# A change to a kernel

A Trainium2 kernel in raw Bass. Each change is traced through the code before it is run; then its result is given, and at the end why.

## The inputs

The reference program's inputs, by name, type and shape:

~~~text
L0_attn_hidden_states: float32 [8, 256, 256]
L0_attn_Wq: float32 [2048, 256]
L0_attn_Wk: float32 [512, 256]
L0_attn_Wv: float32 [512, 256]
L0_attn_Wo: float32 [256, 2048]
L0_attn_bo: float32 [256]
L0_ffn_Wg: float32 [8, 256, 256]
L0_ffn_Wu: float32 [8, 256, 256]
L0_ffn_Wd: float32 [8, 256, 256]
L0_ffn_Ga: float32 [2, 256, 64]
L0_ffn_Gb: float32 [2, 64, 256]
L0_ffn_Ua: float32 [2, 256, 64]
L0_ffn_Ub: float32 [2, 64, 256]
L0_ffn_Da: float32 [2, 256, 64]
L0_ffn_Db: float32 [2, 64, 256]
L0_ffn_Wr: float32 [256, 8]
L0_ffn_temperature: float32 [1]
L1_attn_Wq: float32 [256, 192]
L1_attn_Wk: float32 [256, 192]
L1_attn_Wv: float32 [256, 384]
L1_attn_Wa: float32 [256, 6]
L1_attn_Wb: float32 [256, 6]
L1_attn_Wg: float32 [256, 384]
L1_attn_Wo: float32 [384, 256]
L1_attn_conv_wq: float32 [192, 4]
L1_attn_conv_wk: float32 [192, 4]
L1_attn_conv_wv: float32 [384, 4]
L1_attn_A_log: float32 [6]
L1_attn_dt_bias: float32 [6]
L1_attn_norm_weight: float32 [64]
L1_ffn_gate_W: float32 [6, 256]
L1_ffn_W1: float32 [6, 256, 176]
L1_ffn_b1: float32 [6, 176]
L1_ffn_W2: float32 [6, 176, 256]
L1_ffn_b2: float32 [6, 256]
~~~

## The kernel

This version passes the check below. Parts that the changes do not touch are left out, as marked.

~~~python
import math
from contextlib import ExitStack
import concourse.bass as bass
from concourse import mybir
from concourse.alu_op_type import AluOpType as ALU
ACT = mybir.ActivationFunctionType
F32 = mybir.dt.float32
BF16 = mybir.dt.bfloat16
F32R = mybir.dt.float32r
I32 = mybir.dt.int32
AX_X = mybir.AxisListType.X
P = 128
BATCH, SEQ, HID = 8, 256, 256
# ... lines 14 to 24 left out
        def sb(name, shape, dt=F32):
            return ctx.enter_context(nc.sbuf_tensor(name, shape, dt))
# ... lines 27 to 69 left out
        def sb(name, shape, dt=F32):
            return ctx.enter_context(nc.sbuf_tensor("ln_" + name, shape, dt))
# ... lines 72 to 76 left out
        self.xnT = [first_xnT]
# ... lines 78 to 94 left out
    def root(self, act, S):
        nc = self.nc
        nc.scalar.preload_act_table_set("natural_log_exp_and_others")
        act.wait_ge(S["ln_var_ready"], 1)
        nc.scalar.activation(self.lnv[:], self.veps[:], ACT.Ln).then_inc(S["ln_root_ready"], 1)
        act.wait_ge(S["ln_root_ready"], 1)
        nc.scalar.activation(self.r0[:], self.lnv[:], ACT.Exp, scale=-0.5).then_inc(S["ln_root_ready"], 1)
# ... lines 102 to 133 left out
def attention(nc, r, ahead, next_weights, hidden, w_q, w_k, w_v, w_o, b_o):
    with ExitStack() as ctx:
        def sb(name, shape, dt=F32):
            return ctx.enter_context(nc.sbuf_tensor("a_" + name, shape, dt))
        def sem(name):
            return ctx.enter_context(nc.semaphore("a_" + name))
        ps = ctx.enter_context(nc.psum_tensor("a_ps", [P, 8, 512], F32))
# ... lines 141 to 146 left out
        wo = next_weights.raw[:, 1].rearrange("p e c f -> p (e c f)").rearrange("p (h n) -> p h n", n=HID)
# ... lines 148 to 165 left out
        scores_ready, max_ready, exp_ready, probs_ready = [
            sem(s) for s in ("scores_ready", "max_ready", "exp_ready", "probs_ready")]
# ... lines 168 to 176 left out
        with nc.sbuf_tensor("a_raw", [P, len(BLOCKS_AT), DC, WCOLS], F32) as raw, nc.Block() as block:
# ... lines 178 to 381 left out
                    def queries(h):
                        if h > BETWEEN:
                            pe.wait_ge(out_taken, min(GROUP_TILES, h - BETWEEN + 2))
                        project(KV_JOBS + h, h * HD)
                    def scores(h):
                        pe.wait_ge(proj_taken, KV_JOBS + h + 1)
                        for b in range(GROUP_BATCHES):
                            if h >= 1:
                                pe.wait_ge(exp_ready, 2 * (h - 1) + b + 1)
                            q, k = qT[:, h % 2, :], kT[:, h // REP, :]
                            diagonals = ps[:, SC[b], 0:4 * P].rearrange("p (s k) -> p s k", k=P)[:, 0:3:2, :]
                            nc.tensor.matmul(diagonals, r.ident_bf[:], r.causal_bf[:], start=True, stop=False,
                                             skip_group_check=True)
                            nc.tensor.matmul(ps[:, SC[b], 0:P], q[:, chunk(b, 0)], k[:, chunk(b, 0)],
                                             start=False, stop=True, skip_group_check=True)
                            nc.tensor.matmul(ps[:, SC[b], P:QW], q[:, chunk(b, 1)],
                                             k[:, 2 * b * P:(2 * b + 2) * P], start=False, stop=True,
                                             skip_group_check=True).then_inc(scores_ready, 1)
# ... lines 400 to 460 left out
NE, FE, RANK, NLORA = 8, 256, 64, 2
# ... lines 462 to 466 left out
class GateUpWeights:
    def __init__(self, nc, ctx, Wg, Wu):
        self.sources = (Wg, Wu)
        self.raw = ctx.enter_context(nc.sbuf_tensor("gate_up_raw", [P, 2, NE, DC, FE], F32))
# ... lines 471 to 474 left out
def experts(nc, r, ahead, gate_up_weights, Wd, Ga, Gb, Ua, Ub, Da, Db, Wr, temperature):
    with ExitStack() as ctx:
        def sb(name, shape, dt=F32):
            return ctx.enter_context(nc.sbuf_tensor("b_" + name, shape, dt))
        def sem(name):
            return ctx.enter_context(nc.semaphore("b_" + name))
        ps = ctx.enter_context(nc.psum_tensor("b_ps", [P, 8, 512], F32))
# ... lines 482 to 491 left out
        silu, product = [
            raw[:, 0].rearrange("p e c f -> p (e c f)")[:, k * FC * GROUP:(k + 1) * FC * GROUP].rearrange(
                "p (m t) -> p m t", t=GROUP) for k in range(2)]
        TE = [P, GROUP_TILES, NE]
        z, zone, ez, dist, zw, fb = [sb(s, TE) for s in ("z", "zone", "ez", "dist", "zw", "fb")]
        eq, key, first, second, rest, raw_w = [sb(s, TE) for s in ("eq", "key", "first", "second", "rest", "raw_w")]
# ... lines 498 to 584 left out
        wd = before_rounds.enter_context(nc.sbuf_tensor("b_wd", [P, NE, FC, HID], F32))
# ... lines 586 to 838 left out
DH, DK, DV = 6, 32, 64
KEYS, VALS = DH * DK, DH * DV
TAPS = 4
SUB = 16
BLOCKS = P // SUB
HALVES = SEQ // P
UNITS = DH * HALVES
# ... lines 846 to 854 stand in the diff
    NAMES = "ln_chained ln_var_ready ln_r0_ready ln_xn_ready ln_turned ln_copied ln_summed"
    def __init__(self, nc, ctx):
        def sb(name, shape):
            return ctx.enter_context(nc.sbuf_tensor("all_" + name, shape, F32))
# ... lines 859 to 866 left out
        self.xnT = sb("xnT", [P, DC, TOKENS])
# ... lines 868 to 902 left out
    def root(self, act, part, first, end):
        nc = self.nc
        act.wait_ge(self.var_ready, part + 1)
        nc.scalar.activation(self.lnv[:, first:end], self.veps[:, first:end], ACT.Ln).then_inc(self.r0_ready, 1)
        act.wait_ge(self.r0_ready, 2 * part + 1)
        nc.scalar.activation(self.r0[:, first:end], self.lnv[:, first:end], ACT.Exp, scale=-0.5
                             ).then_inc(self.r0_ready, 1)
# ... lines 910 to 935 left out
EARLY_TILES = 3 * GROUP_TILES
# ... lines 937 to 948 left out
def at(name, b, v):
    return b * PER_BATCH[name] + v
def delta(nc, r, n, w_q, w_k, w_v, w_a, w_b, w_g, w_o, conv_q, conv_k, conv_v, a_log, dt_bias, norm_weight):
    with ExitStack() as ctx:
        def sb(name, shape, dt=F32):
            return ctx.enter_context(nc.sbuf_tensor("c_" + name, shape, dt))
        def sem(name):
            return ctx.enter_context(nc.semaphore("c_" + name))
        ps = ctx.enter_context(nc.psum_tensor("c_ps", [P, 8, 512], F32))
        win = sb("win", [P, DC, 2 * KEYS + VALS])
        wgate = sb("wgate", [P, DC, VALS])
        wab = sb("wab", [P, DC, 2 * DH])
        wo = sb("wo", [P, VALS // P, HID])
        taps = sb("taps", [P, len(JOBS), TAPS])
# ... lines 963 to 968 stand in the diff
        head_ones = sb("head_ones", [P, P])
        own = sb("own", [P, DH, DV])
        ident2 = sb("ident2", [P, HALVES, P])
        urep = sb("urep", [P, SUB, UNITS, SUB])
        inv = sb("inv", [P, UNITS, SUB + 1])
        xnT = n.xnT
# ... lines 975 to 978 left out
        chan = sb("chan", [P, len(JOBS), SEQ])
        square = sb("square", [P, QK_JOBS, SEQ])
        a_all = sb("a_all", [P, DH, SEQ])
        kq = sb("kq", [P, 2, 2, SEQ])
        g_all = sb("g_all", [P, 2, P])
        gates_loaded, loaded, masks = [sem(x) for x in ("gates_loaded", "loaded", "masks")]
        S = {x: sem(x) for x in PER_BATCH}
        def load_weights(sp):
            def row(a, m):
                return a.rearrange("(a n) -> a n", a=1).to_broadcast([P, m])
            for dst, src in ((wab[:, :, 0:DH], w_a.rearrange("(c p) n -> p c n", p=P)),
# ... lines 990 to 1000 stand in the diff
                     (normw[0:DV, :], norm_weight.rearrange("(v a) -> v a", a=1)),
                     (normw[DV:P, :], norm_weight.rearrange("(v a) -> v a", a=1))]
            for dst, src in loads:
                sp.dma_start(dst, src).then_inc(loaded, 16)
            assert len(loads) == LOADS
# ... lines 1006 to 1016 stand in the diff
                                    pattern=[[-DK, P // DK], [0, DK]], channel_multiplier=1).then_inc(masks, 1)
            pool.wait_ge(masks, 2)
            nc.gpsimd.affine_select(out=blocks[:], in_=blocks[:], compare_op=ALU.is_ge, fill=0.0, base=SUB - 1,
                                    pattern=[[SUB, BLOCKS]], channel_multiplier=-1)
            nc.gpsimd.affine_select(out=head_ones[:], in_=head_ones[:], compare_op=ALU.is_ge, fill=0.0,
                                    base=DK - 1, pattern=[[DK, P // DK], [0, DK]],
                                    channel_multiplier=-1).then_inc(masks, 1)
# ... lines 1024 to 1030 stand in the diff
                 ).then_inc(signal, 16)
    for h in range(DH):
        rows = slice((h % 4) * DK, (h % 4 + 1) * DK)
        cols = slice(h * P, (h + 1) * P)
        sp.dma_start(g_all[rows, h // 4, :], g_dram[batch, cols].to_broadcast([DK, P])).then_inc(signal, 16)
SPREADS = 16 * (1 + DH)
class Channels:
    def __init__(self, nc, S, ps, banks, win, taps, chan, square, xnT):
        self.nc, self.S, self.ps, self.banks = nc, S, ps, banks
        self.win, self.taps, self.chan, self.square, self.xnT = win, taps, chan, square, xnT
# ... lines 1041 to 1045 left out
    def job(self, pe, b, j):
        nc, S = self.nc, self.S
        col, m = JOBS[j]
        if self.banks[j // 2] in self.banks[0:j // 2]:
            pe.wait_ge(S["conv_step"], at("conv_step", b, (TAPS - 1) * 2 * (self.banks.index(self.banks[j // 2]) + 1)))
        for c in range(DC):
            mm = nc.tensor.matmul(self.place(j), self.win[:, c, col:col + m], self.xnT[:, c, b * SEQ:(b + 1) * SEQ],
                                  start=(c == 0), stop=(c == DC - 1))
        mm.then_inc(S["job_ready"], 1)
    def tap(self, act, b, j):
        m = JOBS[j][1]
        act.wait_ge(self.S["job_ready"], at("job_ready", b, self.through(j)))
        self.nc.scalar.activation(self.chan[0:m, j, :], self.place(j), ACT.Copy,
                                  scale=self.taps[0:m, j, TAPS - 1:TAPS]).then_inc(self.S["tap_ready"], 1)
# ... lines 1060 to 1069 left out
    def silu(self, act, b, j):
        m = JOBS[j][1]
        act.wait_ge(self.S["conv_step"], at("conv_step", b, (TAPS - 1) * (j + 1)))
        self.nc.scalar.activation(self.chan[0:m, j, :], self.chan[0:m, j, :], ACT.Silu
                                  ).then_inc(self.S["silu_done"], 1)
    def squares(self, pool, b, j):
        m = JOBS[j][1]
# ... lines 1077 to 1083 stand in the diff
    blocks, even_neg, odd_neg, off_blocks, head_ones, own, ident2, urep, inv = consts
    with ExitStack() as ctx:
        def sb(name, shape, dt=F32):
            return ctx.enter_context(nc.sbuf_tensor("cd_" + name, shape, dt))
# ... lines 1088 to 1097 left out
        ab_ready, a_pre, exps_ready, a_in, a_ready, aT_ready, chained, scanned, stored, rate = [
# ... lines 1099 to 1105 stand in the diff
                load_weights(sp)
                sp.wait_ge(scanned, BATCH + 1)
                sp.dma_start(a_dram.rearrange("b (h t) -> h b t", h=DH),
                             aT[:].rearrange("h (b k) p -> h b (k p)", b=BATCH)).then_inc(stored, 16)
# ... lines 1110 to 1114 left out
            def _(act):
# ... lines 1116 to 1124 left out
                act.wait_ge(a_pre, 1)
# ... lines 1126 to 1139 stand in the diff
                make_masks(pool)
                pool.wait_ge(loaded, 16 * LOADS)
                nc.gpsimd.tensor_tensor(wo[:].rearrange("p c n -> p (c n)"), wo[:].rearrange("p c n -> p (c n)"),
# ... lines 1143 to 1146 left out
            def _(pe):
                pe.wait_ge(gates_loaded, 16 * GATE_LOADS)
                for g in range(GROUPS):
# ... lines 1150 to 1157 left out
                    if g + 2 < GROUPS:
# ... lines 1159 to 1172 stand in the diff
                def link(ins):
# ... lines 1174 to 1227 left out
                dve.wait_ge(scanned, BATCH)
                nc.vector.memset(aT[:, :, 0:1], 0.0).then_inc(scanned, 1)
                for q in range(CONVS // 2, CONVS):
# ... lines 1231 to 1237 stand in the diff
            return ctx.enter_context(nc.sbuf_tensor("cb_" + name, shape, dt))
        WIDE = DV + DK
        SET = VALS + WIDE
        WIDES = (DH - 1) * WIDE
        rnorm = sb("rnorm", [P, QK_JOBS, SEQ])
# ... lines 1243 to 1250 left out
        aq = sb("aq", [P, 2, UNITS, 2, P])
# ... lines 1252 to 1260 left out
        ms = sb("ms", [P, HALVES, DH, 1])
        oT = r.first_xnT[:].rearrange("p c t -> p (c t)")[:, 0:HALVES * VALS].rearrange(
# ... lines 1263 to 1269 stand in the diff
        LAST = BATCH - 1
        channels = Channels(nc, S, ps, JOB_BANKS, win, taps, chan, square, xnT)
        def head_cols(h):
            return slice(h * DV, (h + 1) * DV)
        def half_cols(k):
            return slice(k * P, (k + 1) * P)
        def rights(s):
            if s:
# ... lines 1278 to 1292 stand in the diff
            eng.tensor_tensor(
# ... lines 1294 to 1298 left out
        def run(b, f, *args):
            if 0 <= b < BATCH:
                f(b, *args)
        def inside(b):
            return 0 <= b < BATCH
        with nc.Block() as block:
            @block.sync
            def _(sp):
                for c in range(1, BATCH):
                    m = c - 1
                    sp.wait_ge(S["e_ready"], at("e_ready", m, DH))
                    sp.wait_ge(S["kqg_ready"], at("kqg_ready", m, 2))
                    spread_decays(nc, sp, a_dram, g_dram, a_all, g_all, slice(c, c + 1), S["a_spread"])
# ... lines 1312 to 1320 stand in the diff
                    if m >= 2:
                        pool.wait_ge(S["o_ready"], at("o_ready", m - 2, 2))
                    for hs in range(2):
                        nc.gpsimd.tensor_tensor(kqg[:, m % 2, hs], kq[:, hs, :, P:SEQ],
                                                g_all[:, hs:hs + 1, :].to_broadcast([P, 2, P]), ALU.mult
                                                ).then_inc(S["kqg_ready"], 1)
# ... lines 1327 to 1338 left out
                def inverses(m):
                    pool.wait_ge(S["inv_step"], at("inv_step", m, 2 * (SUB - 1)))
                    if m >= 1:
                        pool.wait_ge(S["y_ready"], at("y_ready", m - 1, 2))
# ... lines 1343 to 1350 stand in the diff
            def _(dve):
                def scan(m, h):
# ... lines 1353 to 1361 left out
                def keys_by_token(m):
                    dve.wait_ge(S["klast_ready"], at("klast_ready", m, 1))
                    dve.wait_ge(S["kg_ready"], at("kg_ready", m, 2))
                    nc.vector.tensor_tensor(ktok[:, m % 2], ps[:, K_BANK, 0:KEYS].rearrange("p (h k) -> p h k", h=DH),
# ... lines 1366 to 1371 stand in the diff
                        nc.vector.scalar_tensor_tensor(aq[:, m % 2, h * HALVES + k], src,
                                                       beta[:, m * HALVES + k, h:h + 1],
                                                       E[:, h, k:k + 1, :].to_broadcast([P, 2, P]),
                                                       ALU.mult, ALU.mult).then_inc(S["aq_ready"], 1)
# ... lines 1376 to 1461 left out
                def convolve(c, first, to):
                    for q in range(first, to):
# ... lines 1464 to 1471 stand in the diff
                        n.normalise(dve, r.x, 0, n.RING)
                    if d == LAST:
# ... lines 1474 to 1494 stand in the diff
                    run(m, column_product, 1)
# ... lines 1496 to 1532 left out
                    run(m, column_sum, 10)
                    run(s, keep_state)
# ... lines 1535 to 1559 stand in the diff
                        n.sum_batches(dve, 2)
            @block.scalar
            def _(act):
                def gate_silu(m, k):
                    act.wait_ge(S["gates_ready"], at("gates_ready", m, k + 1))
                    if m >= 2:
                        act.wait_ge(S["gated"], at("gated", m - 2, 1))
# ... lines 1567 to 1582 stand in the diff
                def values_by_token(m, k):
                    act.wait_ge(S["vT_ready"], at("vT_ready", m, k + 1))
                    if k == 0:
                        nc.scalar.copy(right[:, m % 2, 0, 0:VALS], ps[:, V_BANKS[0], 0:VALS]
                                       ).then_inc(S["v_ready"], 1)
# ... lines 1588 to 1636 left out
                def root(d):
                    act.wait_ge(S["eps_added"], at("eps_added", d, 1))
                    nc.scalar.activation(ms[:], ms[:], ACT.Ln).then_inc(S["root_ready"], 1)
                    act.wait_ge(S["root_ready"], at("root_ready", d, 1))
                    nc.scalar.activation(ms[:], ms[:], ACT.Exp, scale=-0.5).then_inc(S["root_ready"], 1)
                def copy_oT(d, half):
# ... lines 1643 to 1656 stand in the diff
                            channels.tap(act, c, j)
                    for q in range(PAIRS + 1):
                        run(s, copy_n, q)
                    if d == LAST:
# ... lines 1661 to 1727 stand in the diff
                        pe.wait_ge(S["n_copied"], at("n_copied", m - 1, 7))
                    rows = KEYS - P
# ... lines 1730 to 1742 left out
                def turn_low(m, p):
# ... lines 1744 to 1746 left out
                    for u in range(2 * HALVES):
                        mm = nc.tensor.transpose(ps[:, L_BANKS[p], u * P:(u + 1) * P],
# ... lines 1749 to 1780 stand in the diff
                        pe.wait_ge(S["n_copied"], at("n_copied", b, PAIRS + p + 1))
                    for k in range(2 * HALVES):
# ... lines 1783 to 1786 left out
                                              start=True, stop=True)
# ... lines 1788 to 1801 stand in the diff
                        pe.wait_ge(S["y_copied"], at("y_copied", b, s + 1))
                        pe.wait_ge(S["n_copied"], at("n_copied", b, PAIRS))
# ... lines 1804 to 1827 left out
                def outputs(b, half):
                    if not half and b + 1 < BATCH:
                        pe.wait_ge(S["v_ready"], at("v_ready", b + 1, 1))
                    if half:
                        for hs, cols in HEAD_SETS:
                            nc.tensor.matmul(ps[:, O_BANKS[1], cols], kqg[:, b % 2, hs, 1, :], state[:, cols],
                                             start=(hs == 0), stop=False, skip_group_check=True)
# ... lines 1835 to 1846 stand in the diff
                                                 of[:, c * P:(c + 1) * P], r.ident[:])
                    mm.then_inc(S["oT_ready"], 1)
# ... lines 1849 to 1875 stand in the diff
# ... lines 1876 to 1878 left out
                    if d == LAST:
# ... lines 1880 to 1915 stand in the diff
# ... lines 1916 to 1923 left out
def routed(nc, r, n, packed, w_gate, out):
    with ExitStack() as ctx:
        def sb(name, shape, dt=F32):
            return ctx.enter_context(nc.sbuf_tensor("d_" + name, shape, dt))
        def sem(name):
            return ctx.enter_context(nc.semaphore("d_" + name))
        ps = ctx.enter_context(nc.psum_tensor("d_ps", [P, 8, 512], F32))
        HIDDEN, OUT = (0, 1, 2, 3), (4, 5)
        gate_w = sb("gate_w", [P, DC, EXPERTS])
        xnT, sums = n.xnT, n.sums
        BE = [1, BATCH, EXPERTS]
        rank_of, index_of = sb("rank_of", [1, 1, EXPERTS]), sb("index_of", [1, 1, EXPERTS])
        prob, eq, key, picked, rest, part = [sb(x, BE) for x in ("prob", "eq", "key", "picked", "rest", "part")]
# ... lines 1937 to 1947 left out
        S = {x: sem(x) for x in names}
# ... lines 1949 to 2154 left out
~~~

## The check

Each version is built for the chip and then run in the instruction-level simulator with its race detector on. The run must end, and the outputs must be finite and agree with the reference within bounds. A version can fail by a data race, a semaphore race, a deadlock, NaN or inf, wrong values, a read of memory that it has not written, or a refusal by the build. The simulator fills memory that was never written with NaN and refuses most reads of bytes that still belong to an earlier tile.

## Change 1, to the kernel above

~~~diff
--- before.py
+++ after.py
@@ -846,9 +846,8 @@
 SET0 = 4 * DV
 GATES = VALS + 2 * DH
 RMS_EPS = 1e-5
-JOBS = ((0, P), (KEYS, P), (P, KEYS - P), (KEYS + P, KEYS - P),
-        (2 * KEYS, P), (2 * KEYS + P, P), (2 * KEYS + 2 * P, P))
-QK_JOBS = 4
+JOBS = tuple((j * P, P) for j in range((2 * KEYS + VALS) // P))
+QK_JOBS = 2 * KEYS // P
 ATANH_TERMS = 8
 class NormAll:
     RING = 8
@@ -963,6 +962,7 @@
         dtb = sb("dtb", [P, 1, DH])
         neg_rate = sb("neg_rate", [P, 1, DH])
         normw = sb("normw", [P, 1])
+        qk_scale = sb("qk_scale", [P, 1])
         blocks = sb("blocks", [P, BLOCKS])
         even_neg, odd_neg = sb("even_neg", [P, 1]), sb("odd_neg", [P, 1])
         off_blocks = sb("off_blocks", [P, 1, P])
@@ -990,11 +990,13 @@
                              (wab[:, :, DH:], w_b.rearrange("(c p) n -> p c n", p=P)),
                              (dtb[:, 0, :], row(dt_bias, DH)), (neg_rate[:, 0, :], row(a_log, DH))):
                 sp.dma_start(dst, src).then_inc(gates_loaded, 16)
-            loads = [(win[:, :, 0:KEYS], w_q.rearrange("(c p) n -> p c n", p=P)),
-                     (win[:, :, KEYS:2 * KEYS], w_k.rearrange("(c p) n -> p c n", p=P)),
+            loads = [(win[:, :, 0:P], w_q[:, 0:P].rearrange("(c p) n -> p c n", p=P)),
+                     (win[:, :, P:2 * P], w_k[:, 0:P].rearrange("(c p) n -> p c n", p=P)),
+                     (win[:, :, 2 * P:P + KEYS], w_q[:, P:KEYS].rearrange("(c p) n -> p c n", p=P)),
+                     (win[:, :, P + KEYS:2 * KEYS], w_k[:, P:KEYS].rearrange("(c p) n -> p c n", p=P)),
                      (win[:, :, 2 * KEYS:], w_v.rearrange("(c p) n -> p c n", p=P)),
                      (taps[:, 0, :], conv_q[0:P, :]), (taps[:, 1, :], conv_k[0:P, :]),
-                     (taps[0:KEYS - P, 2, :], conv_q[P:KEYS, :]), (taps[0:KEYS - P, 3, :], conv_k[P:KEYS, :]),
+                     (taps[0:KEYS - P, 2, :], conv_q[P:KEYS, :]), (taps[KEYS - P:P, 2, :], conv_k[P:KEYS, :]),
                      (taps[:, QK_JOBS:, :], conv_v.rearrange("(j p) n -> p j n", p=P)),
                      (wgate[:], w_g.rearrange("(c p) n -> p c n", p=P)),
                      (wo[:], w_o.rearrange("(c p) n -> p c n", p=P)),
@@ -1006,11 +1008,14 @@
         def make_masks(pool):
             nc.gpsimd.memset(blocks[:], 1.0)
             nc.gpsimd.memset(head_ones[:], 1.0)
+            nc.gpsimd.memset(qk_scale[:], 1.0)
             nc.gpsimd.memset(kq[:], 0.0)
             nc.gpsimd.memset(g_all[:], 0.0)
             nc.gpsimd.memset(state[:], 0.0)
             nc.gpsimd.memset(inv[:, :, 0:1], 1.0).then_inc(masks, 1)
             pool.wait_ge(masks, 1)
+            nc.gpsimd.affine_select(out=qk_scale[:], in_=qk_scale[:], compare_op=ALU.is_ge, fill=float(DK),
+                                    base=P - KEYS, pattern=[[0, 1]], channel_multiplier=1)
             nc.gpsimd.affine_select(out=blocks[:], in_=blocks[:], compare_op=ALU.is_ge, fill=0.0, base=0,
                                     pattern=[[-SUB, BLOCKS]], channel_multiplier=1)
             nc.gpsimd.affine_select(out=head_ones[:], in_=head_ones[:], compare_op=ALU.is_ge, fill=0.0, base=0,
@@ -1024,7 +1029,7 @@
         decays(nc, r, n, ps, S, win, wo, normw, taps, chan, square, a_all, g_all, xnT, wab, dtb, neg_rate, beta, a_dram,
                g_dram, gates_loaded, loaded, masks, load_weights, make_masks,
                (blocks, even_neg, odd_neg, off_blocks, head_ones, own, ident2, urep, inv))
-        batches(nc, r, n, ps, S, win, wgate, wo, taps, blocks, even_neg, odd_neg, off_blocks, head_ones, own,
+        batches(nc, r, n, ps, S, win, wgate, wo, taps, qk_scale, blocks, even_neg, odd_neg, off_blocks, head_ones, own,
                 ident2, urep, inv, xnT, beta, a_dram, g_dram, state, chan, square, kq, a_all, g_all)
 def spread_decays(nc, sp, a_dram, g_dram, a_all, g_all, batch, signal):
     sp.dma_start(a_all[:].rearrange("p h t -> p (h t)"), a_dram[batch].to_broadcast([P, DH * SEQ])
@@ -1077,7 +1082,7 @@
         pool.wait_ge(self.S["silu_done"], at("silu_done", b, j + 1))
         self.nc.gpsimd.tensor_tensor(self.square[0:m, j, :], self.chan[0:m, j, :], self.chan[0:m, j, :], ALU.mult
                                      ).then_inc(self.S["square_ready"], 1)
-LOADS, GATE_LOADS = 12, 4
+LOADS, GATE_LOADS = 14, 4
 CONVS = len(JOBS) * (TAPS - 1)
 def decays(nc, r, n, ps, S, win, wo, normw, taps, chan, square, a_all, g_all, xnT, wab, dtb, neg_rate, beta_all, a_dram,
            g_dram, gates_loaded, loaded, masks, load_weights, make_masks, consts):
@@ -1099,7 +1104,7 @@
             sem(x) for x in ("ab_ready", "a_pre", "exps_ready", "a_in", "a_ready", "aT_ready", "chained", "scanned",
                              "stored", "rate")]
         AB, ROWS = 4, (0, 1, 2, 3)
-        first = Channels(nc, S, ps, (5, 6, 7, 5), win, taps, chan, square, xnT)
+        first = Channels(nc, S, ps, (5, 6, 7), win, taps, chan, square, xnT)
         with nc.Block() as block:
             @block.sync
             def _(sp):
@@ -1126,14 +1131,11 @@
                 nc.scalar.activation(u[:], u[:], ACT.Exp, scale=-1.0).then_inc(exps_ready, 1)
                 nc.scalar.activation(beta_all[:], ab[:, :, DH:], ACT.Exp, scale=-1.0).then_inc(exps_ready, 1)
                 act.wait_ge(loaded, 16 * LOADS)
-                for j in range(len(JOBS) - 1):
+                for j in range(len(JOBS)):
                     first.tap(act, 0, j)
                 act.wait_ge(a_in, 1)
                 nc.scalar.activation(decay[:], poly[:], ACT.Exp).then_inc(a_ready, 1)
-                first.silu(act, 0, 0)
-                first.silu(act, 0, 1)
-                first.tap(act, 0, len(JOBS) - 1)
-                for j in range(2, len(JOBS)):
+                for j in range(len(JOBS)):
                     first.silu(act, 0, j)
             @block.gpsimd
             def _(pool):
@@ -1159,14 +1161,13 @@
                         n.turn(pe, ps, r.ident, g + 2)
                 mm.then_inc(ab_ready, 1)
                 pe.wait_ge(loaded, 16 * LOADS)
-                for j in range(len(JOBS) - 1):
+                for j in range(len(JOBS)):
                     first.job(pe, 0, j)
                 pe.wait_ge(a_ready, 1)
                 for t in range(TILES):
                     col = (t % GROUP_TILES) * P
                     mm = nc.tensor.transpose(ps[0:DH, ROWS[t // GROUP_TILES], col:col + P], decay[:, t, :], r.ident[:])
                 mm.then_inc(aT_ready, 1)
-                first.job(pe, 0, len(JOBS) - 1)
             @block.vector
             def _(dve):
                 done = [0]
@@ -1231,7 +1232,7 @@
                     first.conv(dve, 0, q)
         end_of_round(nc, [gates_loaded, loaded, masks, ab_ready, a_pre, exps_ready, a_in, a_ready, aT_ready, chained, scanned,
                           stored, rate] + list(n.sems))
-def batches(nc, r, n, ps, S, win, wgate, wo, taps, blocks, even_neg, odd_neg, off_blocks, head_ones, own,
+def batches(nc, r, n, ps, S, win, wgate, wo, taps, qk_scale, blocks, even_neg, odd_neg, off_blocks, head_ones, own,
             ident2, urep, inv, xnT, beta, a_dram, g_dram, state, chan, square, kq, a_all, g_all):
     with ExitStack() as ctx:
         def sb(name, shape, dt=F32):
@@ -1263,7 +1264,7 @@
             "p (k c t) -> p k c t", k=HALVES, t=P)
         n.start = 0
         NORM_BANKS, N_BANKS, SCORE_BANKS, K_BANK, V_BANKS = (0, 1), (2, 3, 4), (0, 1), 2, (3, 4)
-        L_BANKS, SET_BANKS, O_BANKS, JOB_BANKS, GATE_BANKS = (0, 1, 2), (5, 6), (3, 5), (7, 7, 4, 0), (1, 2)
+        L_BANKS, SET_BANKS, O_BANKS, JOB_BANKS, GATE_BANKS = (0, 1, 2), (5, 6), (3, 5), (7, 7, 4), (2, 6)
         PAIRS = DH // 2
         TURNED_BANKS, DONE_BANK = (5, 6), 7
         STEPS = 4
@@ -1278,15 +1279,18 @@
                 return [(h, 1, slice(h * WIDE, (h + 1) * WIDE)) for h in range(DH - 1)]
             return [(h, 0, head_cols(h)) for h in range(DH)] + [(DH - 1, 1, slice(VALS, SET))]
         WIDTHS = (SET, WIDES)
+        HALF_ROWS = (slice(0, P // 2), slice(P // 2, P))
         HEAD_SETS = ((0, slice(0, SET0)), (1, slice(SET0, VALS)))
         def wides(t):
             return t[:, 0:WIDES].rearrange("p (h w) -> p h w", w=WIDE)
-        def normalise_channels(engine, eng, b, j, sem_name):
-            m = JOBS[j][1]
+        REST = KEYS - P
+        QUERIES, KEYS_AT = ((0, 0, P, 0, 1), (2, 0, REST, 1, 1)), ((1, 0, P, 0, 0), (2, REST, P, 1, 0))
+        def normalise_channels(engine, eng, b, part, sem_name):
+            j, first, end, hs, kind = part
             engine.wait_ge(S["rnorm_ready"], at("rnorm_ready", b, j + 1))
             if b >= 1:
                 engine.wait_ge(S["kT_ready"], at("kT_ready", b - 1, 1))
-            eng.tensor_tensor(kq[0:m, j // 2, 1 - j % 2, :], chan[0:m, j, :], rnorm[0:m, j, :],
+            eng.tensor_tensor(kq[0:end - first, hs, kind, :], chan[first:end, j, :], rnorm[first:end, j, :],
                               ALU.mult).then_inc(S[sem_name], 1)
         def spread_inverse(eng, p, sem_name):
             us = slice(p * 2 * HALVES, (p + 1) * 2 * HALVES)
@@ -1312,9 +1316,10 @@
                 sp.wait_ge(S["a_spread"], at("a_spread", BATCH, 0))
             @block.gpsimd
             def _(pool):
-                def kept_keys(m):
-                    for j in (0, 2):
-                        normalise_channels(pool, nc.gpsimd, m, j, "kq_pool")
+                def queries(m):
+                    for part in QUERIES:
+                        normalise_channels(pool, nc.gpsimd, m, part, "kq_pool")
+                def decayed_keys(m):
                     pool.wait_ge(S["kq_pool"], at("kq_pool", m, 2))
                     pool.wait_ge(S["kq_vector"], at("kq_vector", m, 2))
                     pool.wait_ge(S["a_spread"], at("a_spread", m + 1, 0))
@@ -1343,8 +1348,9 @@
                     for p in range(1, PAIRS):
                         spread_inverse(nc.gpsimd, p, "td_pool")
                 for t in range(BATCH + 2):
-                    run(t, kept_keys)
+                    run(t, queries)
                     run(t - 2, gated_outputs)
+                    run(t, decayed_keys)
                     run(t + 1, all_squares)
                     run(t, inverses)
             @block.vector
@@ -1366,6 +1372,7 @@
                                             klast[:].to_broadcast([P, DH, DK]), ALU.mult
                                             ).then_inc(S["ktok_ready"], 1)
                 def products(m, h):
+                    dve.wait_ge(S["e_ready"], at("e_ready", m, h + 1))
                     dve.wait_ge(S["scores_ready"], at("scores_ready", m, h + 1))
                     for k in range(HALVES):
                         src = ps[:, SCORE_BANKS[h % 2], k * 2 * P:(k + 1) * 2 * P].rearrange("p (c t) -> p c t", c=2)
@@ -1464,8 +1471,11 @@
                         channels.conv(dve, c, q)
                 for t in range(BATCH + 2):
                     c, m, s, d = t + 1, t, t - 1, t - 2
-                    for h in range(DH):
-                        run(m, scan, h)
+                    for part in KEYS_AT:
+                        if inside(m):
+                            normalise_channels(dve, nc.vector, m, part, "kq_vector")
+                    run(m, scan, 0)
+                    run(m, scan, 1)
                     if s == LAST:
                         n.statistics(dve, r.x, 0, 0, EARLY_TILES)
                         n.newton(dve, 0, 0, EARLY_TILES)
@@ -1474,21 +1484,21 @@
                         n.normalise(dve, r.x, n.RING, EARLY_TILES)
                         n.sum_batches(dve, 0)
                         n.sum_batches(dve, 1)
-                    run(m, last_decays)
-                    for j in (1, 3):
-                        if inside(m):
-                            normalise_channels(dve, nc.vector, m, j, "kq_vector")
                     run(m, products, 0)
                     run(c, convolve, 0, 1)
                     run(m, products, 1)
-                    run(c, convolve, 1, 3)
+                    run(c, convolve, 1, 2)
+                    run(m, scan, 2)
+                    run(m, scan, 3)
                     run(m, products, 2)
-                    run(c, convolve, 3, 4)
+                    run(c, convolve, 2, 4)
                     run(m, products, 3)
-                    run(c, convolve, 4, 5)
+                    run(m, scan, 4)
+                    run(m, scan, 5)
                     run(m, products, 4)
-                    run(c, convolve, 5, 6)
+                    run(c, convolve, 4, 6)
                     run(m, products, 5)
+                    run(m, last_decays)
                     run(m, fold_even)
                     run(m, fold_odd)
                     run(m, shuffles)
@@ -1535,25 +1545,23 @@
                     run(m, column_product, 11)
                     run(c, convolve, 13, 14)
                     run(m, column_sum, 11)
-                    run(c, convolve, 14, 15)
                     run(m, column_product, 12)
                     run(s, second_values)
                     run(m, column_sum, 12)
                     run(s, mean_square, 0)
                     run(m, column_product, 13)
+                    run(c, convolve, 14, 15)
+                    run(m, column_sum, 13)
                     run(c, convolve, 15, 16)
-                    run(m, column_sum, 13)
-                    run(c, convolve, 16, 17)
                     run(m, column_product, 14)
-                    run(c, convolve, 17, 18)
-                    run(m, column_sum, 14)
-                    run(c, convolve, 18, 19)
-                    run(m, column_product, 15)
                     run(d, add_out, 0)
                     run(d, add_out, 1)
+                    run(m, column_sum, 14)
+                    run(c, convolve, 16, 17)
+                    run(m, column_product, 15)
                     run(s, mean_square, 1)
                     run(m, column_sum, 15)
-                    run(c, convolve, 19, 21)
+                    run(c, convolve, 17, 18)
                     run(m, first_inverse)
                     run(s, add_epsilon)
                     if d == LAST:
@@ -1567,16 +1575,19 @@
                     nc.scalar.activation(gate[:, m % 2, k].rearrange("p h v -> p (h v)"),
                                          ps[:, GATE_BANKS[k], 0:VALS], ACT.Silu).then_inc(S["gate_taken"], 1)
                 def norm_ln(m, j):
-                    rows = JOBS[j][1]
-                    act.wait_ge(S["norms_ready"], at("norms_ready", m, 2 * (j // 2) + 2))
-                    nc.scalar.activation(rnorm[0:rows, j, :],
-                                         ps[0:rows, NORM_BANKS[j // 2], (j % 2) * SEQ:(j % 2 + 1) * SEQ],
-                                         ACT.Ln, scale=float(DK) if j % 2 == 0 else 1.0).then_inc(S["ln_ready"], 1)
+                    act.wait_ge(S["norms_ready"], at("norms_ready", m, min(2 * (j // 2) + 2, QK_JOBS)))
+                    nc.scalar.activation(rnorm[:, j, :],
+                                         ps[:, NORM_BANKS[j // 2], (j % 2) * SEQ:(j % 2 + 1) * SEQ],
+                                         ACT.Ln, scale=(float(DK), 1.0, qk_scale[:])[j]).then_inc(S["ln_ready"], 1)
                 def norm_exp(m, j):
-                    rows = JOBS[j][1]
                     act.wait_ge(S["ln_ready"], at("ln_ready", m, j + 1))
-                    nc.scalar.activation(rnorm[0:rows, j, :], rnorm[0:rows, j, :], ACT.Exp, scale=-0.5
+                    nc.scalar.activation(rnorm[:, j, :], rnorm[:, j, :], ACT.Exp, scale=-0.5
                                          ).then_inc(S["rnorm_ready"], 1)
+                def norm_roots(m):
+                    for j in range(QK_JOBS):
+                        norm_ln(m, j)
+                    for j in range(QK_JOBS):
+                        norm_exp(m, j)
                 def channels_free(c):
                     act.wait_ge(S["kq_pool"], at("kq_pool", c - 1, 2))
                     act.wait_ge(S["kq_vector"], at("kq_vector", c - 1, 2))
@@ -1643,14 +1654,13 @@
                     act.wait_ge(S["oT_ready"], at("oT_ready", d, half + 1))
                     nc.scalar.copy(oT[:, half].rearrange("p c t -> p (c t)"), ps[:, TURNED_BANKS[half], 0:VALS]
                                    ).then_inc(S["oT_copied"], 1)
+                nc.scalar.preload_act_table_set("natural_log_exp_and_others")
+                norm_roots(0)
                 for t in range(BATCH + 2):
                     c, m, s, d = t + 1, t, t - 1, t - 2
-                    nc.scalar.preload_act_table_set("natural_log_exp_and_others")
-                    run(d, root)
-                    for j in range(QK_JOBS):
-                        run(m, norm_ln, j)
-                    for j in range(QK_JOBS):
-                        run(m, norm_exp, j)
+                    if s == LAST:
+                        nc.scalar.preload_act_table_set("natural_log_exp_and_others")
+                        n.root(act, 0, 0, EARLY_TILES)
                     run(c, channels_free)
                     for j in (0, 1):
                         if inside(c):
@@ -1661,67 +1671,67 @@
                         n.copy(act, ps, 0)
                     run(d, copy_oT, 0)
                     run(d, copy_oT, 1)
-                    if s == LAST:
-                        n.root(act, 0, 0, EARLY_TILES)
                     if d == LAST:
                         n.copy(act, ps, 1)
                         n.copy(act, ps, 2)
                     for q in range(PAIRS + 1, 3 * PAIRS):
                         run(s, copy_n, q)
                     run(s, copy_y, 0)
-                    for j in (2, 3):
-                        if inside(c):
-                            channels.tap(act, c, j)
+                    if inside(c):
+                        channels.tap(act, c, 2)
                     run(s, copy_y, 1)
+                    if inside(c):
+                        channels.silu(act, c, 0)
+                        channels.silu(act, c, 1)
                     run(m, second_keys)
                     run(m, values_by_token, 0)
                     run(m, values_by_token, 1)
                     if inside(c):
-                        channels.silu(act, c, 0)
-                        channels.silu(act, c, 1)
+                        channels.tap(act, c, 3)
+                        channels.silu(act, c, 2)
                         channels.tap(act, c, 4)
                         channels.tap(act, c, 5)
                     run(s, solved_keys)
                     run(s, copy_wkT)
                     run(s, squares, 0)
                     run(s, save_output, 0)
-                    if inside(c):
-                        channels.tap(act, c, 6)
-                        channels.silu(act, c, 2)
-                        channels.silu(act, c, 3)
+                    if inside(m):
+                        nc.scalar.preload_act_table_set("natural_log_exp_and_others")
+                    run(c, norm_roots)
                     run(s, squares, 1)
                     run(s, save_output, 1)
+                    run(s, root)
+                    run(m, gate_silu, 0)
+                    run(m, gate_silu, 1)
                     if inside(c):
-                        channels.silu(act, c, 4)
-                    run(m, gate_silu, 0)
-                    if inside(c):
-                        channels.silu(act, c, 5)
-                        channels.silu(act, c, 6)
-                    run(m, gate_silu, 1)
+                        for j in range(QK_JOBS, len(JOBS)):
+                            channels.silu(act, c, j)
             @block.tensor
             def _(pe):
                 def norms(m, j):
-                    rows = JOBS[j][1]
                     pe.wait_ge(S["square_ready"], at("square_ready", m, j + 1))
-                    if j == 0:
-                        pe.wait_ge(S["conv_step"], at("conv_step", m, CONVS))
-                    if j == 2 and m >= 1:
-                        pe.wait_ge(S["gate_taken"], at("gate_taken", m - 1, 1))
-                    nc.tensor.matmul(ps[0:rows, NORM_BANKS[j // 2], (j % 2) * SEQ:(j % 2 + 1) * SEQ],
-                                     head_ones[0:rows, 0:rows], square[0:rows, j, :], start=True, stop=True
+                    if m >= 1:
+                        pe.wait_ge(S["l_ready"], at("l_ready", m - 1, j // 2 + 1))
+                    nc.tensor.matmul(ps[:, NORM_BANKS[j // 2], (j % 2) * SEQ:(j % 2 + 1) * SEQ],
+                                     head_ones[:], square[:, j, :], start=True, stop=True
                                      ).then_inc(S["norms_ready"], 1)
-                def scores(m, h):
-                    rows = slice((h % 4) * DK, (h % 4 + 1) * DK)
-                    if h == 0:
+                def all_norms(m):
+                    for j in range(QK_JOBS):
+                        norms(m, j)
+                def scores(m, first):
+                    if first == 0:
                         pe.wait_ge(S["kq_pool"], at("kq_pool", m, 2))
                         pe.wait_ge(S["kq_vector"], at("kq_vector", m, 2))
-                    if h >= 2:
-                        pe.wait_ge(S["aq_ready"], at("aq_ready", m, HALVES * (h - 1)))
+                    else:
+                        pe.wait_ge(S["aq_ready"], at("aq_ready", m, HALVES * first))
                     for k in range(HALVES):
-                        mm = nc.tensor.matmul(ps[:, SCORE_BANKS[h % 2], k * 2 * P:(k + 1) * 2 * P],
-                                              kq[rows, h // 4, 0, half_cols(k)], kq[rows, h // 4, :, half_cols(k)],
-                                              start=True, stop=True)
-                    mm.then_inc(S["scores_ready"], 1)
+                        for h in (first, first + 1):
+                            rows = slice((h % 4) * DK, (h % 4 + 1) * DK)
+                            mm = nc.tensor.matmul(ps[:, SCORE_BANKS[h % 2], k * 2 * P:(k + 1) * 2 * P],
+                                                  kq[rows, h // 4, 0, half_cols(k)],
+                                                  kq[rows, h // 4, :, half_cols(k)], start=True, stop=True)
+                            if k == HALVES - 1:
+                                mm.then_inc(S["scores_ready"], 1)
                 def turn_keys(m):
                     pe.wait_ge(S["kqg_ready"], at("kqg_ready", m, 2))
                     if m >= 1:
@@ -1749,32 +1759,31 @@
                                                  aq[:, m % 2, p * 2 * HALVES + u, 0, :], r.ident[:])
                     mm.then_inc(S["lT_ready"], 1)
                 def gates(m, k):
-                    pe.wait_ge(S["l_ready"], at("l_ready", m, k + 2))
+                    pe.wait_ge(S["l_ready"], at("l_ready", m, PAIRS))
                     tokens = slice(m * SEQ + k * P, m * SEQ + (k + 1) * P)
                     for c in range(DC):
                         mm = nc.tensor.matmul(ps[:, GATE_BANKS[k], 0:VALS], xnT[:, c, tokens], wgate[:, c, :],
                                               start=(c == 0), stop=(c == DC - 1))
                     mm.then_inc(S["gates_ready"], 1)
                 def job(c, j):
-                    m = c - 1
+                    if j == 0:
+                        pe.wait_ge(S["conv_step"], at("conv_step", c - 1, (TAPS - 1) * 4))
                     if j == 0 and c >= 4:
                         pe.wait_ge(S["out_added"], at("out_added", c - 4, 2))
                     if j == 4:
-                        pe.wait_ge(S["v_ready"], at("v_ready", m, 3))
-                    if j == 6:
-                        pe.wait_ge(S["l_ready"], at("l_ready", m, 1))
+                        pe.wait_ge(S["v_ready"], at("v_ready", c - 1, 3))
                     channels.job(pe, c, j)
                 def n_product(b, q):
                     kind, p = divmod(q, PAIRS)
                     if q == 0:
                         pe.wait_ge(S["td_vector"], at("td_vector", b, 1))
-                        pe.wait_ge(S["gate_taken"], at("gate_taken", b, 2))
+                        pe.wait_ge(S["gate_taken"], at("gate_taken", b, 1))
                     elif kind == 0:
                         pe.wait_ge(S["td_pool"], at("td_pool", b, p))
                     if q == 1 and b >= 1:
                         pe.wait_ge(S["saved"], at("saved", b - 1, 1))
                     if q == 2 and b + 1 < BATCH:
-                        pe.wait_ge(S["conv_step"], at("conv_step", b + 1, (TAPS - 1) * 6))
+                        pe.wait_ge(S["conv_step"], at("conv_step", b + 1, CONVS))
                     if kind:
                         pe.wait_ge(S["n_copied"], at("n_copied", b, q - 2))
                     if kind == 2:
@@ -1788,14 +1797,16 @@
                     mm.then_inc(S["n_ready"], 1)
                 def multiply(s, mat, src, signal):
                     for h, half, cols in rights(s):
-                        mm = nc.tensor.matmul(ps[:, SET_BANKS[s], cols], mat[:, h * HALVES + half, :],
-                                              src[:, cols], start=True, stop=True)
+                        for rows in HALF_ROWS:
+                            mm = nc.tensor.matmul(ps[rows, SET_BANKS[s], cols], mat[:, h * HALVES + half, rows],
+                                                  src[:, cols], start=True, stop=True)
                     mm.then_inc(S[signal], 1)
                 def solve_blocks(b, s):
                     if b >= 1:
                         pe.wait_ge(S["oT_copied"], at("oT_copied", b - 1, s + 1))
                     pe.wait_ge(S["v_ready"], at("v_ready", b, 3))
                     pe.wait_ge(S["kg_ready"], at("kg_ready", b, 2))
+                    pe.wait_ge(S["gate_taken"], at("gate_taken", b, 2))
                     multiply(s, tdT, right[:, b % 2, s], "y_ready")
                 def step(b, k, s):
                     if k == 0:
@@ -1835,12 +1846,15 @@
                         pe.wait_ge(S["x1_ready"], at("x1_ready", b, 1))
                     for h in range(DH):
                         src = x1[:, head_cols(h)] if half else y[:, 0, head_cols(h)]
-                        mm = nc.tensor.matmul(ps[:, O_BANKS[half], head_cols(h)],
-                                              aq[:, b % 2, h * HALVES + half, 1, :], src, start=not half, stop=True,
-                                              skip_group_check=bool(half))
+                        for rows in HALF_ROWS:
+                            mm = nc.tensor.matmul(ps[rows, O_BANKS[half], head_cols(h)],
+                                                  aq[:, b % 2, h * HALVES + half, 1, rows], src, start=not half,
+                                                  stop=True, skip_group_check=bool(half))
                     mm.then_inc(S["o_ready"], 1)
                 def turn_out(d, half):
                     pe.wait_ge(S["o_done"], at("o_done", d, 1))
+                    if half and d + 1 < BATCH:
+                        pe.wait_ge(S["gate_taken"], at("gate_taken", d + 1, 2))
                     of = o[:, half].rearrange("p h v -> p (h v)")
                     for c in range(VALS // P):
                         mm = nc.tensor.transpose(ps[:, TURNED_BANKS[half], c * P:(c + 1) * P],
@@ -1849,27 +1863,24 @@
                 def project_out(d, half):
                     pe.wait_ge(S["oT_copied"], at("oT_copied", d, half + 1))
                     if not half and d + 3 < BATCH:
-                        pe.wait_ge(S["conv_step"], at("conv_step", d + 3, (TAPS - 1) * QK_JOBS))
+                        pe.wait_ge(S["conv_step"], at("conv_step", d + 3, (TAPS - 1) * 4))
                     elif not half:
                         pe.wait_ge(S["out_added"], at("out_added", d - 1, 2))
                     for c in range(VALS // P):
                         mm = nc.tensor.matmul(ps[:, DONE_BANK, half * HID:(half + 1) * HID], oT[:, half, c, :], wo[:, c, :],
                                               start=(c == 0), stop=(c == VALS // P - 1))
                     mm.then_inc(S["out_ready"], 1)
+                all_norms(0)
                 for t in range(BATCH + 2):
                     c, m, s, d = t + 1, t, t - 1, t - 2
-                    for j in range(QK_JOBS):
-                        run(m, norms, j)
                     run(c, job, 0)
                     run(c, job, 1)
+                    run(m, scores, 0)
                     run(s, n_product, 0)
-                    run(m, scores, 0)
                     run(s, n_product, 1)
-                    run(m, scores, 1)
                     run(s, n_product, 2)
                     run(m, scores, 2)
                     run(s, n_product, 3)
-                    run(m, scores, 3)
                     if d == LAST:
                         pe.wait_ge(S["saved"], at("saved", LAST, 2))
                         n.turn(pe, ps, r.ident, 0)
@@ -1880,36 +1891,34 @@
                         n.turn(pe, ps, r.ident, 2)
                     run(s, n_product, 4)
                     run(m, scores, 4)
-                    run(s, n_product, 5)
-                    run(m, scores, 5)
-                    for q in range(2 * PAIRS, 3 * PAIRS):
+                    for q in range(PAIRS + 2, 3 * PAIRS):
                         run(s, n_product, q)
                     run(s, solve_blocks, 0)
+                    run(s, solve_blocks, 1)
                     run(c, job, 2)
                     run(c, job, 3)
-                    run(s, solve_blocks, 1)
                     run(m, turn_keys)
                     run(s, step, 0, 0)
+                    run(s, step, 0, 1)
                     run(m, turn_values, 0)
-                    run(s, step, 0, 1)
                     run(m, turn_values, 1)
                     run(s, step, 1, 0)
+                    run(s, step, 1, 1)
                     run(m, turn_low, 0)
-                    run(s, step, 1, 1)
                     run(m, turn_low, 1)
                     run(s, step, 2, 0)
+                    run(s, step, 2, 1)
                     run(m, turn_low, 2)
-                    run(s, step, 2, 1)
                     run(c, job, 4)
                     run(s, step, 3, 0)
+                    run(s, step, 3, 1)
                     run(c, job, 5)
-                    run(s, step, 3, 1)
                     run(s, new_state)
                     run(d, project_out, 0)
                     run(s, turn_solved_keys)
                     run(s, outputs, 0)
+                    run(c, all_norms)
                     run(s, known)
-                    run(c, job, 6)
                     run(d, project_out, 1)
                     run(s, outputs, 1)
                     run(m, gates, 0)
~~~

### Trace

1. The hunks in order.
- `JOBS`: six jobs of 128 columns; `QK_JOBS` 4 to 3; `CONVS` 21 to 18.
- New `qk_scale` [P,1]: memset and affine_select on Pool, passed to `batches`.
- `loads`: `win` columns reordered, `taps` rows 64:128 of slot 2 filled, `LOADS` 14.
- `decays`: `first` uses banks (5,6,7); the late seventh job goes.
- `JOB_BANKS` (7,7,4), `GATE_BANKS` (2,6).
- `normalise_channels` takes parts; Pool splits `queries` from `decayed_keys`.
- DVE: keys first, scans interleaved, `products` gains an `e_ready` wait, convolutions end at 18.
- ACT: `norm_roots` runs one batch ahead, `root` runs for s, taps and silus move, `n.root` moves up.
- PE: norms one batch ahead, scores in pairs, 64-row outputs, new bank waits.

2. Packing. KEYS is 192, so `win` columns 0:128 hold q, 128:256 k, 256:320 the rest of q, 320:384 the rest of k, 384:768 v. No column is missed. `taps` slot 2 takes conv_q in rows 0:64 and conv_k in rows 64:128; slots 3 to 5 take 384 conv_v rows. DMA count: five for `win`, four q/k taps, one conv_v, `wgate`, `wo`, two `normw`: 14, agreeing with `LOADS`.

3. `qk_scale`. Is it written before ACT reads it? The memset precedes the memset of `inv` that raises `masks`, with `pool.wait_ge(masks, 1)` before the select. On Pool, each core owns its 16 partitions, and both instructions touch the same ones. The value p - 64 >= 0 keeps 1.0 in rows 64 to 127 (keys); rows 0 to 63 get 32.0 (queries), agreeing with `float(DK)` and 1.0 for jobs 0 and 1. The reader lives in `batches`, a later block. A [P,1] scale pointer is a legal ACTIVATE operand.

4. Norms. `head_ones` is block diagonal in 32s, so job 2's q and k heads stay apart. Jobs 0 and 1 go to bank 0, job 2 to bank 1. `norm_ln` waits min(2,3)=2, 2, then min(4,3)=3: no ACT read meets a PE write in its bank. The per-batch totals of `norms_ready`, `ln_ready` and `rnorm_ready` are in left-out lines; nothing is concluded from them.

5. Parts. Queries: job 0 to kq[0:128,0,1], job 2 rows 0:64 to kq[0:64,1,1]. Keys: job 1 to kq[0:128,0,0], job 2 rows 64:128 to kq[0:64,1,0]. The old formula put q in kind 1 and k in kind 0, so the layout is unchanged. Both inputs of the last one start at partition 64, the same quadrant, which is not the two-quadrant form the Trainium skill's VectorE page warns about. Each side still raises its semaphore twice.

6. Overwriting one batch ahead. `norm_roots(c)` writes `rnorm` in the iteration where batch m is normalised. ACT ran `channels_free(c)` first, waiting `kq_pool` and `kq_vector` of c-1 at 2, so the readers have finished. `chan[:,2]` is covered the same way. Job 3 is now a value channel: its tap comes after `values_by_token(m, 1)`, which waits `vT_ready` 2. `square` is rewritten only after silu(c), which follows that same chain through norms(m).

7. Banks 0 and 1. `norms(c, j)` waits `l_ready` at m, j//2+1: 1, 1, 2, matching `L_BANKS` 0 and 1. Scores of the next batch wait for kq, hence for the Ln reads. Pairs 2 and 4 wait `aq_ready` 4 and 8, which is products 0,1 and then 0..3, freeing both banks. Heads of a pair use different row tiles but different banks, so the row-tile bank rule is not broken. Dropping the `conv_step` wait on norm 0 is covered since no job uses bank 0 now.

8. Banks 2 and 6 for gates. `gates` waits `l_ready` at 3, freeing bank 2; `n_product` q=0 then waits `gate_taken` 1. Could gate 1 hit the solve's bank 6? `outputs(s, 1)` waits `x1_ready` on PE before `gates(m, 0)`; the exact reads of bank 6 are in left-out lines. In the other direction, `solve_blocks` waits `gate_taken` 2 of b, and `turn_out` half 1 waits `gate_taken(d+1, 2)`, skipped only for d=7, when no ninth gate exists.

9. Banks 7 and 4. `job(c,0)` waits `conv_step` 12 of c-1, the end of jobs 2 and 3. `Channels.job` at j=2 finds bank 7 again and waits 3*2*1=6. `project_out(d,0)` waits 12 of d+3=c. For bank 4, `n_product` q=2 waits all 18 of b+1, which DVE finished the iteration before.

10. Is there a cycle? PE at `job(c,2)` needs conv 5, which DVE does after products 4; `scores(m,4)` was issued before it. ACT: `copy_y` 0, then tap 2, then `copy_y` 1; PE issues both solves before job 2, so tap 2 does not starve a solve. Silus 0 and 1 need conv 3 and 6. Silu 2 needs conv 9, fed by tap 2 (and tap 3 if taps pair), both earlier on ACT. PE's `all_norms(c)` needs square 3, from Pool after `decayed_keys(m)`, which needs kq and the spread of m; that spread was released by batch m-1. `known` follows, and DVE's `second_values` is after conv 13, needing taps 4 and 5. ACT's `norm_roots(c)` sits after `save_output(s,0)`, whose matmuls PE issues before the norms. No loop appears.

11. E moves under the products: scan and product are both on DVE, and program order alone would not make the read safe. `dve.wait_ge(S["e_ready"], at("e_ready", m, h + 1))` closes it. `last_decays` now follows all six scans and `keys_by_token` still waits `klast_ready`.

12. First and last trips. t=0: `all_norms(0)` skips the `l_ready` wait, and `norm_roots(0)` precedes the loop. t=7: c is outside, so the next roots are skipped; the preload still serves `root(6)`. t=8: the preload under `s == LAST` serves `n.root` and `root(7)`, with no Silu between. `n.root` waits for statistics, which DVE does at the top of that trip, before `n.newton`.

13. The 64-row matmuls. Each fills partitions 0:64 or 64:128 of one bank; zero regions are per quadrant, so the halves do not clear each other. The increment rides the last one, and the Trainium skill's TensorE page says matmuls complete in program order. In `outputs` half 1 the state matmuls cover all 128 rows first, so both halves add onto written bits.

14. Weighing. No fault follows from the printed lines. The riskiest new access is gate 1 in bank 6; the new `gate_taken` waits close it towards the solve, and `x1_ready` orders it after the earlier outputs. Left-out counts and convolution places keep some doubt. The forecast is a pass.

Verdict before the run: it passes the check (chance of passing: 75 in 100).

### Result

The version passed the check. It also gave the right result on a Trainium2 chip.

## Why change 1 passed

A near version failed with a data race:

~~~text
PsumBankConflict: PSUM bank conflict (core 0): PE WRITE(c_ps) and the earlier DVE READ(c_ps) both use PSUM bank 7, partitions 0-31, and nothing orders them: the earlier instruction is DVE instruction #1841 and engine PE is only synchronized with DVE instructions through #1839.
[cut]
~~~

From that version to this one:

~~~diff
--- before.py
+++ after.py
@@ -1659,4 +1659,7 @@
                 for t in range(BATCH + 2):
                     c, m, s, d = t + 1, t, t - 1, t - 2
+                    if s == LAST:
+                        nc.scalar.preload_act_table_set("natural_log_exp_and_others")
+                        n.root(act, 0, 0, EARLY_TILES)
                     run(c, channels_free)
                     for j in (0, 1):
@@ -1693,5 +1696,5 @@
                     run(s, squares, 0)
                     run(s, save_output, 0)
-                    if inside(c) or inside(s):
+                    if inside(m):
                         nc.scalar.preload_act_table_set("natural_log_exp_and_others")
                     run(c, norm_roots)
@@ -1699,6 +1702,4 @@
                     run(s, save_output, 1)
                     run(s, root)
-                    if s == LAST:
-                        n.root(act, 0, 0, EARLY_TILES)
                     run(m, gate_silu, 0)
                     run(m, gate_silu, 1)
@@ -1863,5 +1864,5 @@
                     pe.wait_ge(S["oT_copied"], at("oT_copied", d, half + 1))
                     if not half and d + 3 < BATCH:
-                        pe.wait_ge(S["conv_step"], at("conv_step", d + 3, (TAPS - 1) * QK_JOBS))
+                        pe.wait_ge(S["conv_step"], at("conv_step", d + 3, (TAPS - 1) * 4))
                     elif not half:
                         pe.wait_ge(S["out_added"], at("out_added", d - 1, 2))
~~~

The easiest place to break is PSUM bank 7, which jobs 0 to 3 share with `project_out` (`DONE_BANK = 7`). Before this change `(TAPS - 1) * QK_JOBS` was 3*4 = 12 steps, one triple for each job in bank 7. `QK_JOBS` is now 2*192/128 = 3, while `JOB_BANKS` (7,7,4) still puts jobs 2 and 3 in bank 7.

The near version kept the old expression, so its wait covered 9 steps, jobs 0 to 2. `project_out(d, 0)` could then start while DVE was still in job 3's last step, 12. Its message fits: a PE write in bank 7 against DVE read #1841, with PE synchronized only through #1839. The pair is likely the `project_out` matmul and a convolution step of job 3; the message does not name them.

This version writes `(TAPS - 1) * 4`, that is 12, as the passing kernel had through `QK_JOBS` = 4. `job` uses the same literal before reusing the bank.

The deciding rule is in the Trainium skill's PSUM page and the message: two engines on one bank and quadrant must be ordered, whatever columns they touch. The near version's other differing lines, around `n.root` and the preload, bear on no bank 7 access; what they do alone is not run.

The trace in hindsight. The forecast was right. Step 9 decided it: "`project_out(d,0)` waits 12 of d+3=c", and 3*4 is 12, which covers jobs 0 to 3 in bank 7. It did not spell out that the former expression now gives 9, nor that for d of 5 and above no job remains to fill the bank. Step 14 named bank 6 as the riskiest access; the near version broke in bank 7. Step 4 left the per-batch totals open, and step 8 rested partly on left-out lines (reads of bank 6), as did step 10's claim of no cycle. The pass settles these doubts for the simulator, and the run on the chip gave the right result.

To carry over. When a constant changes because work is repacked, check each semaphore wait computed from it against the work that still shares the PSUM bank: here a job count fell to 3 while four jobs stayed in bank 7.
